# A change to a kernel

A Trainium2 kernel in raw Bass. Each change is traced through the code before it is run; then its result is given, and at the end why.

## The kernel

This version passes the check below. Parts that the changes do not touch are left out, as marked.

~~~python
import concourse.bass as bass
from concourse import mybir
from contextlib import ExitStack
def graph_and_experts(nc, x, src, dst, edge, gnn_w, gnn_b, diff_w, wr, br, wgate, bgate,
                      w1, w3, w2, coef, paths, ctrl, f1, f2, out):
    F32, BF16, I32 = mybir.dt.float32, mybir.dt.bfloat16, mybir.dt.int32
    ALU, ACT, AX = mybir.AluOpType, mybir.ActivationFunctionType, mybir.AxisListType
    P = 128
    N, D = x.shape
    H = N // P
    KC = D // P
    E = src.shape[0]
    T = E // P
    NP = coef.shape[0]
    U = 32
    NS = D // U
    G = wr.shape[1]
    EX = wgate.shape[1]
    HC = w2.shape[0] // P
    STEPS = diff_w.shape[0] - 1
    TG = 16
    NG = N // TG
    ES = ctrl.shape[1]
    FC = f2.shape[0] // P
    EQ = ES // FC
    FE = P // EQ
    PH = P // TG
    ROWQ = 4
    RQ = P // ROWQ
    EQX = EX // ROWQ
    QF = FC // EQ
    GR = 32 // TG
    NR = P // 32
    BLOCKS = [10, 14, 10]
    FIRST = [0, 10, 24]
    KEPT = [8, 6, 4]
    PT = 4
    PE_TILES = 8
    PT2 = [k - PT for k in KEPT]
    ROW_PATHS = -(-NP // 3)
    COL_PATHS = -(-NP // 6)
    assert NS ** 6 <= 2 ** 24
    LEAD, REST_LEAD = 6, 11
    NB = len(BLOCKS)
    QT = -(-PE_TILES // 4)
    BMAX = max(BLOCKS)
    LATE = FIRST[2]
    SLOTS = 12
    OWN_SLOTS, XN_SLOTS, PART_SLOTS = 5, 2, 3
    DR = 5
    BEHIND = 14
    DIRECT = [0, 2, 0]
    SUMS_LEAD = 8
    FREE_SLOTS = 2
    POOLED, POOLED_FROM = 3, 12
    assert KEPT[NB - 1] == PT
    SPLIT = 7
    KEPT_AT = BLOCKS[2] - KEPT[2] - (BLOCKS[2] - SPLIT)
    SPLIT_ROWS = 2
    OH_A, OH_B = 7, 9
    STEP_W = N + 2
    assert sum(BLOCKS) == T and STEPS == 3
    with ExitStack() as ctx:
        def sb(name, shape, dt=F32):
            return ctx.enter_context(nc.sbuf_tensor(name, shape, dt))
        def sem(name):
            return ctx.enter_context(nc.semaphore(name))
        psum = ctx.enter_context(nc.psum_tensor("psum", [P, 8 * 512], F32))
        bank = [psum[:, i * 512:(i + 1) * 512] for i in range(8)]
        def product_sums(room, n, k):
            b = room.bitcast(mybir.dt.uint8).rearrange("p (s e) -> p s e", e=4 * n)
            return b[:, bass.ds(k, 1), :].rearrange("p o e -> p (o e)").bitcast(F32)
        def path_sums(k):
            return product_sums(psum[:, 4 * 512:], PT * U, k)
        def more_sums(b, k):
            return product_sums(psum[:, 0:NS * PT2[b] * U], PT2[b] * U, k)
        def carve(base, dt_size=4):
            at = [0]
            flat = base
            def take(shape, dt=F32):
                n = 1
                for s in shape:
                    n *= s
                words = n if dt != BF16 else (n + 1) // 2
                v = flat[:, at[0]:at[0] + words]
                at[0] += words
                assert at[0] <= flat.shape[1], (at[0], flat.shape)
                if dt != F32:
                    v = v.bitcast(dt)
                names = "abcd"[:len(shape)]
                if len(shape) > 1:
                    v = v.rearrange(f"p ({' '.join(names)}) -> p {' '.join(names)}",
                                    **{c: s for c, s in zip(names, shape)})
                return v
            return take
        xs = sb("xs", [P, H, D])
        xn = sb("xn", [P, H, D])
        edges = sb("edges", [P, T, D])
        src_t = sb("src_t", [P, H, PE_TILES * P], BF16)
        xn_rows = nc.dram_tensor("xn_rows", [N, D], F32, kind="Internal").ap()
        big = sb("big", [P, (2 * BLOCKS[0] + BLOCKS[1] + BLOCKS[1] - KEPT[1]) * D + T * STEP_W // 2 + 2 * T + 3 * NP])
        prod = sb("prod", [P, OWN_SLOTS, BMAX, U])
        dst_oh = sb("dst_oh", [P, DR, N])
        xparts = sb("xparts", [P, 3, H, D], BF16)
        ident = sb("ident", [P, P])
        iota_w = sb("iota_w", [P, STEP_W], BF16)
        iota_b = iota_w[:, 0:N]
        node_id = sb("node_id", [P, H])
        zero_b = sb("zero_b", [P, P], BF16)
        tie = sb("tie", [P, P])
        take = carve(sb("row_room", [P, EQ + P // EQ + 2 * PH + GR + 2 * P])[:])
# ... lines 112 to 126 left out
        def extra_slots(room, n):
            return room[:, 0:n * BMAX * U].rearrange("p (s t u) -> p s t u", s=n, u=U)
# ... lines 129 to 131 left out
        for room, n in ((xparts[:].rearrange("p k h d -> p (k h d)").bitcast(F32), PART_SLOTS),
                        (src_t[:].rearrange("p h n -> p (h n)").bitcast(F32), SLOTS - OWN_SLOTS - XN_SLOTS - PART_SLOTS)):
            slots += [extra_slots(room, n)[:, i] for i in range(n)]
        def slot(n):
            return slots[n % SLOTS]
        def pooled(n):
            return n >= NP * (NB - 1) + POOLED_FROM
        def pool_sums_at(n):
            return max(0, n - NP * (NB - 1) - POOLED_FROM)
        def scaled_at(n):
            if pooled(n):
                return bank[n % 2][:, 0:BLOCKS[NB - 1] * U].rearrange("p (t u) -> p t u", u=U)
            return slot(n)[:, 0:BLOCKS[n // NP], :]
        def direct(b, p):
            return p < DIRECT[b]
        take = carve(big[:, :])
        w_sb = take([KC, D])
        w1_sb = take([KC, w1.shape[1]])
        w3_sb = take([KC, w3.shape[1]])
        w2_sb = take([HC, D])
        src_oh = take([T, N], BF16)
        take = carve(big[:, :])
        x1g = [take([BLOCKS[0], D]), take([BLOCKS[1], D])]
        late_sums = take([BLOCKS[1] - KEPT[1], D])
        sum_room = [take([BLOCKS[0], D]), late_sums]
        step_room = take([T * STEP_W], BF16)
        steps = step_room.rearrange("p (t n) -> p t n", n=STEP_W)
        dst_ohb = step_room[:, 0:T * N].rearrange("p (t n) -> p t n", n=N)
        idx_i = take([2, T], I32)
        path_i = take([NP, 3], I32)[0:1]
        kept_sums = [sum_room[0][:, 0:KEPT[0], :], x1g[1][:, 0:KEPT[1], :], sum_room[0][:, 0:KEPT[2], :]]
        rest_sums = [sum_room[0][:, KEPT[0]:, :], sum_room[1], sum_room[0][:, KEPT[2]:, :]]
        take = carve(x1g[1].rearrange("p t f -> p (t f)"))
        sum_parts = take([SPLIT, 3, D], BF16)
        late_rows = edges[:, LATE:T, :]
        late = late_rows.rearrange("p t f -> p (t f)")
        rows_of = [x1g[0], x1g[1], late_rows]
        def edges_of(b):
            lo = FIRST[b] if b < NB - 1 else 0
            return edges[:, lo:lo + BLOCKS[b], :]
        take = carve(late)
        xnT = take([KC, N])
        bias_b = take([D])
        eye = take([H, N])
        adj = take([H, N])
        cur = take([H, D])
# ... lines 178 to 186 left out
        take = carve(late)
# ... lines 188 to 192 left out
        src_b = take([T], BF16)
        ident_b = take([P], BF16)
        dw_b = take([STEPS + 1])
        route_bias = take([G + EX])
        tw_sb = take([H * EX])
        w_cat = take([KC, G + EX])
        take = carve(x1g[0].rearrange("p t f -> p (t f)"))
        f1_parts = [take([KC // 2, f1.shape[1]])]
        ctrl_sb = take([KC, ES])
        take = carve(edges[:, BLOCKS[0]:LATE, :].rearrange("p t f -> p (t f)"))
        f1_parts.append(take([KC // 2, f1.shape[1]]))
        f2_lo = take([6, D])
        f2_hi = carve(late)([FC - 6, D])
        take = carve(big[:, BLOCKS[0] * D:])
        xnT2 = take([KC, N])
        logit = take([P])
        top = take([PH])
        permT = take([P])
        permT_b = take([P], BF16)
        perm_r = take([H, FC, GR, EQ])
# ... lines 213 to 219 left out
        row_left = take([SPLIT_ROWS, H, D])
        def load_words(engine, lo, n):
            regs = [engine.alloc_register(f"{engine.engine.name}_word{load_words.made + i}") for i in range(n)]
            load_words.made += n
            engine.load(regs, path_w[0:1, lo:lo + n])
            return [engine.snap(r, donate=True, min_val=0, max_val=NS ** 6 - 1) for r in regs]
        load_words.made = 0
        def moved(engine, value, top):
            reg = engine.alloc_register(f"{engine.engine.name}_moved{load_words.made}")
            load_words.made += 1
            engine.reg_mov(reg, value)
            return engine.snap(reg, donate=True, min_val=0, max_val=top)
        def move_word(engine, words, i):
            words[i] = moved(engine, words[i], NS ** 6 - 1)
        def column(word, field):
            v = word
            if field:
                v = v // NS ** field
            if field < 5:
                v = v % NS
            return nc.s_assert_within(v, 0, NS - 1,
                                      skip_runtime_bounds_check_because="segment numbers are below the segments")
        def segment(ap, seg):
            b = ap.bitcast(mybir.dt.uint8).rearrange("p t (s u) -> p t s u", u=4 * U)
            return b[:, :, bass.ds(seg, 1), :].rearrange("p t o u -> p t (o u)").bitcast(mybir.dt.float32)
        def first_column(words, p):
            return column(words[p % ROW_PATHS], 2 * (p // ROW_PATHS))
        def out_column(words, p):
            return column(words[p % ROW_PATHS], 2 * (p // ROW_PATHS) + 1)
        def single_column(words, p):
            return column(words[p // 6], p % 6)
        def scatter_order(b):
            tiles = [FIRST[b] + i % BLOCKS[b] for i in range(KEPT[b], KEPT[b] + BLOCKS[b])]
            return [(FIRST[b] + i, t) for i, t in enumerate(tiles)]
        def tile_sums(b, t):
            i = t - FIRST[b]
            return kept_sums[b][:, i, :] if i < KEPT[b] else rest_sums[b][:, i - KEPT[b], :]
        def scatter_paths(b):
            n = BLOCKS[b - 1] if b else 0
            return [1 + i * (NP - 4) // n for i in range(n)]
        scatter_tile = {n: t for b in range(NB) for n, t in scatter_order(b)}
        split_tiles = [t for _, t in scatter_order(NB - 1)][BLOCKS[NB - 1] - SPLIT:]
        def gather_bank(t):
            return bank[(0, 1, 2, 4, 5, 6, 7, 3)[t % 8]]
        def sum_banks(b):
            return [4, 5, 6, 7] + list(range(PT2[b]))
        def banks_before(b):
            return sum(len(sum_banks(i)) for i in range(b))
        def rows_bank(q, h):
            return bank[(6, 7, 0, 1, 2, 3, 4, 5)[H * q + h]]
        def y_rows(i):
            k, r = divmod(i, NR)
            return yT[:, 2 * k:2 * k + 2].rearrange("p k c (h r n) -> p h (k c) r n", h=H, r=NR)[:, :, :, r, :]
        def f1_sb(kc):
            return f1_parts[kc // 2][:, kc % 2, :]
        def f2_sb(c):
            return f2_lo[:, c, :] if c < 6 else f2_hi[:, c - 6, :]
        x_in, idx_in, w_in, w1_in, w3_in, w2_in = (sem(n) for n in
                                                   ("x_in", "idx_in", "w_in", "w1_in", "w3_in", "w2_in"))
        edge_in = [sem(f"edge_in{b}") for b in range(NB)]
        ctrl_in, f1_in, f2_in, f2b_in, small_in, stored = (sem(n) for n in ("ctrl_in", "f1_in", "f2_in", "f2b_in", "small_in", "stored"))
        bias_in, path_in, packed = sem("bias_in"), sem("path_in"), sem("packed")
        made = sem("made")
# ... lines 283 to 302 left out
        mults, sums, psums = sem("mults"), sem("sums"), sem("psums")
        cleared = [sem(f"cleared{b}") for b in range(NB)]
        pool_sums = sem("pool_sums")
        block_out = sem("block_out")
        scattered, x3_ready = sem("scattered"), sem("x3_ready")
# ... lines 308 to 321 left out
        def by_vector(t):
            return t % 3 == 2
        def halves(ap):
            return ap.rearrange("(h p) f -> p h f", p=P)
        def rows(ap):
            return ap.rearrange("(c p) n -> p c n", p=P)
        edge_v = edge.rearrange("(p t) f -> p t f", p=P)
        @block.sync
        def _(sp):
            sp.dma_start(idx_i[:, 0], src.rearrange("(p t) -> p t", p=P)).then_inc(idx_in, 16)
            sp.dma_start(idx_i[:, 1], dst.rearrange("(p t) -> p t", p=P)).then_inc(idx_in, 16)
            sp.dma_start(xs[:], halves(x)).then_inc(x_in, 16)
            sp.dma_start(w_sb, rows(gnn_w)).then_inc(w_in, 16)
            sp.dma_start(bias_b, gnn_b.rearrange("(o n) -> o n", o=1).broadcast_to([P, D])).then_inc(bias_in, 16)
            sp.dma_start(dw_b, diff_w.rearrange("(o n) -> o n", o=1).broadcast_to([P, STEPS + 1])).then_inc(bias_in, 16)
            sp.dma_start(route_bias[:, 0:G], br.rearrange("(o n) -> o n", o=1).broadcast_to([P, G])).then_inc(small_in, 16)
            sp.dma_start(route_bias[:, G:], bgate.rearrange("(o n) -> o n", o=1).broadcast_to([P, EX])).then_inc(small_in, 16)
            sp.dma_start(w_cat[:, :, 0:G], rows(wr)).then_inc(small_in, 16)
            sp.dma_start(w_cat[:, :, G:], rows(wgate)).then_inc(small_in, 16)
            sp.dma_start(coef_b[:], coef.rearrange("(o n) -> o n", o=1).broadcast_to([P, NP])).then_inc(small_in, 16)
            sp.dma_start(path_i, paths.rearrange("(o n) k -> o n k", o=1)).then_inc(path_in, 16)
            sp.dma_start(w1_sb, rows(w1)).then_inc(w1_in, 16)
            sp.dma_start(w3_sb, rows(w3)).then_inc(w3_in, 16)
            sp.dma_start(w2_sb, rows(w2)).then_inc(w2_in, 16)
            for b in range(NB - 1):
                sp.dma_start(edges_of(b), edge_v[:, FIRST[b]:FIRST[b] + BLOCKS[b], :]).then_inc(edge_in[b], 16)
            for h in range(H):
                sp.wait_ge(xn_ready, H + h + 2)
                sp.dma_start(xn_rows[h * P:(h + 1) * P, :], xn[:, h, :]).then_inc(xn_out, 16)
            for i in range(BLOCKS[2] // 2):
                sp.wait_ge(mults, NP + 6 * i)
                sp.dma_start(edges_of(2)[:, 2 * i:2 * i + 2, :], edge_v[:, LATE + 2 * i:LATE + 2 * i + 2, :])\
                    .then_inc(edge_in[NB - 1], 16)
            sp.wait_ge(mults, NP * (NB - 1))
            sp.dma_start(ctrl_sb, rows(ctrl)).then_inc(ctrl_in, 16)
            w = f1.shape[1] // 2
            for i in range(2 * KC):
                sp.wait_ge(mults, NP * (NB - 1) + 4 + 5 * i)
                sp.dma_start(f1_sb(i // 2)[:, i % 2 * w:(i % 2 + 1) * w], rows(f1)[:, i // 2, i % 2 * w:(i % 2 + 1) * w])\
                    .then_inc(f1_in, 16)
            for i in range(0, 6, 2):
                sp.wait_ge(mults, NP * (NB - 1) + 44 + 3 * i)
                sp.dma_start(f2_lo[:, i:i + 2, :], rows(f2)[:, i:i + 2, :]).then_inc(f2_in, 16)
            sp.wait_ge(mults, NP * NB)
            sp.dma_start(f2_hi, rows(f2)[:, 6:FC, :]).then_inc(f2b_in, 16)
            for i, (h, lo, hi) in enumerate(((0, 0, D), (1, 0, D // 2), (1, D // 2, D))):
                sp.wait_ge(fin, i + 1)
                sp.dma_start(halves(out)[:, h, lo:hi], xs[:, h, lo:hi]).then_inc(stored, 16)
            sp.wait_ge(stored, 16 * 3)
        @block.gpsimd
        def _(pool):
            def eye_of(ap, base, made_at):
                pool.wait_ge(made, made_at)
                return nc.gpsimd.affine_select(out=ap, in_=ap, compare_op=ALU.not_equal, fill=1.0, base=base,
                                               pattern=[[-1, ap.shape[-1]]], channel_multiplier=1)
            nc.gpsimd.memset(ident[:], 0.0).then_inc(made, 1)
            nc.gpsimd.memset(ident_b, 0.0).then_inc(made, 1)
            nc.gpsimd.memset(eye, 0.0).then_inc(made, 1)
            nc.gpsimd.memset(zero_b[:], 0.0).then_inc(const, 1)
            nc.gpsimd.iota(iota_w[:], pattern=[[1, STEP_W]], base=0, channel_multiplier=0,
                           allow_small_or_imprecise_dtypes=True).then_inc(const, 1)
# ... lines 383 to 397 left out
            def gather_rows(b):
                if b == 0:
                    pool.wait_ge(xn_out, 16 * H)
                for i in range(0 if b else PE_TILES, BLOCKS[b]):
                    n = FIRST[b] + i - FIRST[1]
                    if n >= 4:
                        pool.wait_ge(mults, 3 * (n - 3))
                    nc.gpsimd.indirect_dma_start(
                        out=rows_of[b][:, i, :], out_offset=None, in_=xn_rows,
                        in_offset=bass.IndirectOffsetOnAxis(ap=idx_i[:, 0, FIRST[b] + i:FIRST[b] + i + 1], axis=0))\
                        .then_inc(row_in[b], 16)
            pool.wait_ge(cnt_ps, 1)
            nc.gpsimd.memset(rest_sums[0], 0.0).then_inc(cleared[0], 1)
            nc.gpsimd.memset(rest_sums[1][:, 4:, :], 0.0).then_inc(cleared[1], 1)
            pool.wait_ge(hid, HC // 2)
            nc.gpsimd.memset(select, 0.0).then_inc(made, 1)
            nc.gpsimd.iota(tie[:].rearrange("p (g t) -> p g t", t=TG), pattern=[[0, PH], [1, TG]], base=0,
                           channel_multiplier=0, allow_small_or_imprecise_dtypes=True).then_inc(sel_ready, 1)
            se_v = select.rearrange("k (c g e) -> k c g e", g=PH, e=EQ)
            for h in range(H):
                pool.wait_ge(made, 8 + h)
                nc.gpsimd.affine_select(out=se_v, in_=se_v, compare_op=ALU.not_equal, fill=1.0, base=-ES * h,
                                        pattern=[[-EQ, FC], [0, PH], [-1, EQ]], channel_multiplier=1)\
                    .then_inc(sel_ready if h else made, 1)
            gather_rows(0)
            gather_rows(1)
            gather_rows(2)
            pool.wait_ge(packed, 3)
            words = load_words(pool, 0, ROW_PATHS)
            def add_pooled(n):
                pool.wait_ge(mults, n + 1)
                if n == NP * (NB - 1) + POOLED_FROM:
                    pool.wait_ge(sums, n)
                else:
                    pool.wait_ge(pool_sums, pool_sums_at(n))
                v = segment(rest_sums[NB - 1][:, 0:POOLED, :], out_column(words, n % NP))
                nc.gpsimd.tensor_tensor(v, v, slot(n)[:, PT:PT + POOLED, :], ALU.add).then_inc(pool_sums, 1)
            for n in range(NP * (NB - 1) + POOLED_FROM, NP * NB):
                add_pooled(n)
        @block.scalar
        def _(act):
            def root_of_variance(n, h):
                act.wait_ge(var_ready, H * n + h + 1)
                scale = rinv2[:, h, :] if n == 1 else 1.0
                nc.scalar.activation(root[:, h:h + 1], mv[:, h, 1:2], ACT.Sqrt, bias=eps[:], scale=scale).then_inc(root_ready, 1)
            def normalise_first(n, of):
                act.wait_ge(centred, n)
                nc.scalar.activation(xn[:, 0, :], of[:, 0, :], ACT.Identity, bias=shift[:], scale=rstd[:, 0:1]).then_inc(xn_act, 1)
            def copy_xnT(stage, to, h):
                act.wait_ge(xnT_ps, (0, 2, 5)[stage] + h + 1)
                chunks = KC if stage == 0 or h == 0 else KC // 2
                nc.scalar.activation(to[:, 0:chunks, h * P:(h + 1) * P],
                                     bank[h][:, 0:chunks * P].rearrange("p (c n) -> p c n", n=P), ACT.Copy).then_inc(xnT_a, 1)
            act.wait_ge(const, 4)
            def copy_broadcast(lo, hi):
                for q in range(lo, hi):
                    n = min(4, PE_TILES - 4 * q) * P
                    act.wait_ge(bc_ps, q + 1)
                    nc.scalar.activation(src_bc[:, q * 512:q * 512 + n], bank[6 + q % 2][:, 0:n], ACT.Copy)\
                        .then_inc(bc_copied, 1)
            nc.scalar.activation(root[:, H:H + 1], eps[:], ACT.Sqrt)
            scalar_tiles = [t for t in range(T) if not by_vector(t)]
            def make_steps(lo, hi):
                for t in scalar_tiles[lo:hi]:
                    nc.scalar.activation(steps[:, t, :], iota_w[:], ACT.Sign, bias=idx_f[:, 2, t:t + 1], scale=-1.0)\
                        .then_inc(steps_a, 1)
# ... lines 464 to 502 left out
            def copy_gathered(t):
                act.wait_ge(gat_ps, t + 1)
                nc.scalar.activation(x1g[0][:, t, :], gather_bank(t), ACT.Copy).then_inc(gathered, 1)
            def one_hot(n):
                act.wait_ge(scattered, n - DR + 1)
                nc.scalar.activation(dst_oh[:, n % DR, :], dst_ohb[:, scatter_tile[n], :], ACT.Copy).then_inc(dst_made, 1)
            def scattered_at(n):
                b = max(i for i in range(NB) if FIRST[i] <= n)
                return NP * (b + 1) + scatter_paths(b + 1)[n - FIRST[b]]
            def scale(n):
                b, p = n // NP, n % NP
                if p == DIRECT[b]:
                    act.wait_ge(edge_in[b], 16 if b < NB - 1 else 16 * (BLOCKS[b] // 2))
                if b and (p % 6 == 0 or p == DIRECT[b]):
                    move_word(act, words, p // 6)
                if n == FREE_SLOTS:
                    act.wait_ge(xn_out, 16 * H)
                if n == FREE_SLOTS + XN_SLOTS:
                    act.wait_ge(part_r, 2 * H)
                if n == OWN_SLOTS + XN_SLOTS:
                    act.wait_ge(gat_ps, PE_TILES)
                if pooled(n):
                    if not pooled(n - 1):
                        act.wait_ge(block_out, banks_before(NB - 1))
                    act.wait_ge(mults, n - 1)
                elif n >= SLOTS:
                    act.wait_ge(psums, n + 1 - SLOTS)
                    act.wait_ge(sums, n + 1 - SLOTS)
                nc.scalar.activation(scaled_at(n),
                                     segment(edges_of(b), single_column(words, p)),
                                     ACT.Copy, scale=coef_b[:, p:p + 1]).then_inc(scaled, 1)
            def copy_sums(b, lo, hi):
                if b >= 2:
                    act.wait_ge(scattered, FIRST[b - 1])
                for i, q in enumerate(sum_banks(b)[lo:hi], lo):
                    act.wait_ge(psums, NP * (b + 1))
                    if i < PT:
                        nc.scalar.activation(
                            kept_sums[b][:, 0:PT, i * P:(i + 1) * P].rearrange("p t (k u) -> p k t u", u=U),
                            bank[q].rearrange("p (k t u) -> p k t u", t=PT, u=U), ACT.Copy).then_inc(block_out, 1)
                    else:
                        w = D // PT2[b]
                        nc.scalar.activation(
                            kept_sums[b][:, PT:KEPT[b], (i - PT) * w:(i - PT + 1) * w].rearrange("p t (k u) -> p k t u", u=U),
                            bank[q].rearrange("p (k t u) -> p k t u", t=PT2[b], u=U), ACT.Copy).then_inc(block_out, 1)
            act.wait_ge(small_in, 16 * 5)
            for n in range(FREE_SLOTS + XN_SLOTS):
                scale(n)
            for t in range(0, PE_TILES, 2):
                copy_gathered(t)
            for n in range(FREE_SLOTS + XN_SLOTS, NP * NB):
                b, p = n // NP, n % NP
                if b == 1 and p == SUMS_LEAD:
                    copy_sums(0, 0, 8)
                if b == 2 and p == 0:
                    act.wait_ge(scattered, FIRST[1])
                    for i in range(BLOCKS[b] - KEPT[b]):
                        nc.scalar.activation(rest_sums[b][:, i, :], zero_b[:, 0:1].broadcast_to([P, D]), ACT.Copy)\
                            .then_inc(cleared[b], 1)
                for m in range(DR, T - SPLIT):
                    if scattered_at(m - DR) + BEHIND == n:
                        one_hot(m)
                if not direct(b, p):
                    scale(n)
                if b == 2 and p == LEAD - 1:
                    copy_sums(1, 0, PT)
                if b == 2 and p == REST_LEAD - 1:
                    copy_sums(1, PT, 8)
            for m in range(DR, T - SPLIT):
                if scattered_at(m - DR) + BEHIND >= NP * NB:
                    one_hot(m)
            act.wait_ge(sums, NP * NB)
            act.wait_ge(pool_sums, NP - POOLED_FROM)
            act.wait_ge(scattered, FIRST[2])
            kept_banks = len(sum_banks(NB - 1))
            for i in range(SPLIT + 1):
                if i == KEPT_AT:
                    act.wait_ge(block_out, banks_before(NB))
                if i < SPLIT:
                    nc.scalar.activation(sum_parts[:, i, 0, :], tile_sums(NB - 1, split_tiles[i]), ACT.Copy).then_inc(hi_done, 1)
                if i:
                    act.wait_ge(left_done, i)
# ... lines 585 to 588 left out
            def keep_x3(h):
                if h:
                    act.wait_ge(xn_ready, 2 * H + 2)
                nc.scalar.activation(xs[:, h, :], bank[2 + h], ACT.Copy).then_inc(x3_ready, 1)
            root_of_variance(3, 0)
            normalise_first(2, psum[:, 2 * 512:4 * 512].rearrange("p (h d) -> p h d", h=H))
# ... lines 595 to 607 left out
            def keep_hidden(k):
                act.wait_ge(hidT_ps, k + 1)
                nc.scalar.activation(hid_bd[:, 8 * k:8 * k + 8, :].rearrange("p c n -> p (c n)"), bank[4 + k], ACT.Copy)\
                    .then_inc(bd_made, 1)
            keep_hidden(0)
            def row_high(q, h):
                act.wait_ge(rows_ps, H * q + h + 1)
                nc.scalar.activation(row_parts[:, q, h, 0, :], rows_bank(q, h), ACT.Copy).then_inc(rows_hi, 1)
            def row_middle(q, h):
                act.wait_ge(rows_left, H * q + h + 1)
                nc.scalar.activation(row_parts[:, q, h, 1, :], row_left[:, q, h, :], ACT.Copy).then_inc(rows_mid, 1)
            def keep_rows(q):
                act.wait_ge(rows_ps, H * q + 1)
                nc.scalar.activation(made_rows[:, q - SPLIT_ROWS, 0, :], rows_bank(q, 0), ACT.Copy).then_inc(rows_h0, 1)
# ... lines 622 to 633 left out
        def _(dve):
            links = [0]
            lns = [0]
            def link(ins):
                links[0] += 1
                ins.then_inc(chain, 1)
                dve.wait_ge(chain, links[0])
            def variance(h, of=xs[:]):
                link(nc.vector.bn_stats(out=stats[:, h, :], in_=of[:, h, :]))
                nc.vector.bn_aggr(out=mv[:, h, :], in_=stats[:, h, :]).then_inc(var_ready, 1)
            def inverse(h, by_rows):
                lns[0] += 1
                dve.wait_ge(root_ready, lns[0])
                link(nc.vector.reciprocal(rstd[:, h:h + 1], root[:, h:h + 1]))
                if by_rows:
                    link(nc.vector.tensor_tensor(rstd[:, h:h + 1], rstd[:, h:h + 1], rinv[:, h, :], ALU.mult))
            def normalise(h, of=xs[:], by_rows=False):
                inverse(h, by_rows)
                nc.vector.tensor_scalar(xn[:, h, :], of[:, h, :], mv[:, h, 0:1], rstd[:, h:h + 1],
                                        ALU.subtract, ALU.mult).then_inc(xn_ready, 1)
            def centre(by_rows=False):
                inverse(0, by_rows)
                nc.vector.scalar_tensor_tensor(out=shift[:], in0=mv[:, 0, 0:1], scalar=-1.0, in1=rstd[:, 0:1],
                                               op0=ALU.mult, op1=ALU.mult).then_inc(centred, 1)
            def copy_xnT(stage, to):
                dve.wait_ge(xnT_ps, (0, 2, 5)[stage] + 3)
                nc.vector.tensor_copy(to[:, KC // 2:, P:2 * P], bank[7][:, 0:KC // 2 * P].rearrange("p (c n) -> p c n", n=P))\
                    .then_inc(xnT_v, 1)
            def one_hots(lo, hi):
                for t in range(lo, hi):
                    nc.vector.tensor_scalar(src_oh[:, t, :], iota_b, idx_f[:, 0, t:t + 1], None, ALU.is_equal)\
                        .then_inc(onehot, 1)
                    if by_vector(t):
                        nc.vector.tensor_scalar(steps[:, t, :], iota_w[:], idx_f[:, 2, t:t + 1], None, ALU.is_le)\
                            .then_inc(steps_v, 1)
            def dst_one_hots(lo, hi):
                for t in range(lo, hi):
                    nc.vector.tensor_scalar(dst_ohb[:, t, :], iota_b, idx_f[:, 1, t:t + 1], None, ALU.is_equal)\
                        .then_inc(dst_hot, 1)
# ... lines 673 to 692 left out
            def src_one_hots(lo, hi):
                for q in range(lo, hi):
                    n = min(4, PE_TILES - 4 * q) * P
                    dve.wait_ge(bc_copied, q + 1)
                    for h in range(H):
                        nc.vector.tensor_scalar(src_t[:, h, q * 512:q * 512 + n], src_bc[:, q * 512:q * 512 + n],
                                                node_id[:, h:h + 1], None, ALU.is_equal).then_inc(src_made, 1)
# ... lines 700 to 746 left out
            R = H * (1 + G)
            sm = [0]
            def room(n):
                v = small[:, sm[0]:sm[0] + n]
                sm[0] += n
                return v
# ... lines 753 to 765 left out
            def pairs():
                return room(R * G * G).rearrange("p (r i j) -> p r i j", i=G, j=G)
# ... lines 768 to 804 left out
                def part(lo, n):
                    return path_w[:, lo:lo + n].rearrange("o (n k) -> o n k", k=1)
# ... lines 807 to 824 left out
            def hidden(c):
                dve.wait_ge(gated, c + 1)
                nc.vector.tensor_tensor(hT[:, c, :], gate[c % 2], bank[2 + c % 4][:, N:2 * N], ALU.mult).then_inc(hid, 1)
# ... lines 828 to 842 left out
            def fold(to, of, k):
                return nc.vector.tensor_reduce(to.rearrange("p (e o) -> p e o", o=1), of.rearrange("p (a e) -> p e a", e=k), AX.X,
                                               ALU.add)
            def count_runs(to, of, k):
                return nc.vector.tensor_reduce(to.rearrange("p (e o) -> p e o", o=1), of.rearrange("p (e a) -> p e a", e=k), AX.X,
                                               ALU.add)
# ... lines 849 to 874 left out
            for t in range(1, PE_TILES, 2):
                dve.wait_ge(gat_ps, t + 1)
                nc.vector.tensor_copy(x1g[0][:, t, :], gather_bank(t)).then_inc(gathered_odd, 1)
            dve.wait_ge(gathered_odd, PE_TILES // 2)
            words += [[None] * len(words[0]) for _ in range(1, NB)]
            def multiply(n):
# ... lines 881 to 886 left out
                if p == 0:
                    if b == 0:
                        dve.wait_ge(gathered, PE_TILES // 2)
                        dve.wait_ge(row_in[b], 16 * (tiles - PE_TILES))
                    else:
                        dve.wait_ge(row_in[b], 16 * tiles)
                    if direct(b, 0):
                        dve.wait_ge(edge_in[b], 16)
                v = slot(n)[:, 0:tiles, :]
                if direct(b, p):
                    if n >= SLOTS:
                        dve.wait_ge(psums, n + 1 - SLOTS)
                    i2 = single_column(words[b][ROW_PATHS:], p)
                    nc.vector.scalar_tensor_tensor(
                        out=v, in0=segment(xg[:, 0:tiles, :], first_column(words[b], p)), scalar=coef_b[:, p:p + 1],
                        in1=segment(edges_of(b), i2), op0=ALU.mult, op1=ALU.mult).then_inc(mults, 1)
                    return
                dve.wait_ge(scaled, sum(not direct(*divmod(m, NP)) for m in range(n + 1)))
                if pooled(n):
                    dve.wait_ge(psums, n + 1 - SLOTS)
                    dve.wait_ge(pool_sums, pool_sums_at(n + 1 - SLOTS))
                nc.vector.tensor_tensor(v, segment(xg[:, 0:tiles, :], first_column(words[b], p)), scaled_at(n), ALU.mult)\
                    .then_inc(mults, 1)
            def add(n):
                b, p = divmod(n, NP)
                if p == 0:
                    dve.wait_ge(mults, n + 1)
                    dve.wait_ge(cleared[b], (1, 2, BLOCKS[b] - KEPT[b])[b])
                if n:
                    dve.wait_ge(sums, n)
                skip = POOLED if pooled(n) else 0
                v = segment(rest_sums[b][:, skip:, :], out_column(words[b], p))
                nc.vector.tensor_tensor(v, v, slot(n)[:, KEPT[b] + skip:BLOCKS[b], :], ALU.add).then_inc(sums, 1)
            multiply(0)
            for n in range(NP * NB):
# ... lines 922 to 972 left out
            def row_rest(q, h):
                dve.wait_ge(rows_hi, H * q + h + 1)
                nc.vector.tensor_tensor(row_left[:, q, h, :], rows_bank(q, h), row_parts[:, q, h, 0, :], ALU.subtract)\
                    .then_inc(rows_left, 1)
            def row_low(q, h):
                dve.wait_ge(rows_mid, H * q + h + 1)
                nc.vector.tensor_tensor(row_parts[:, q, h, 2, :], row_left[:, q, h, :], row_parts[:, q, h, 1, :], ALU.subtract)\
                    .then_inc(rows_lo, 1)
            def keep_rows(q):
                dve.wait_ge(rows_ps, H * q + 2)
                nc.vector.tensor_copy(made_rows[:, q - SPLIT_ROWS, 1, :], rows_bank(q, 1)).then_inc(rows_h1, 1)
# ... lines 984 to 998 left out
        def _(pe):
            mm = nc.tensor.matmul
            def keep_warm(to, n):
                for _ in range(n):
                    mm(to[:, 0:N], zero_b[:], iota_b, start=True, stop=True)
# ... lines 1004 to 1017 left out
            def wait_xnT(stage, h, kc):
                if kc == 0:
                    pe.wait_ge(xnT_a, H * stage + h + 1)
                if stage and h and kc == KC // 2:
                    pe.wait_ge(xnT_v, stage)
# ... lines 1023 to 1026 left out
            def broadcast(q):
                if q >= 2:
                    pe.wait_ge(bc_copied, q - 1)
                for t in range(4 * q, min(4 * q + 4, PE_TILES)):
                    last = mm(bank[6 + q % 2][:, (t % 4) * P:(t % 4 + 1) * P], src_b[:, t:t + 1].broadcast_to([P, P]),
                              ident_b, start=True, stop=True)
                last.then_inc(bc_ps, 1)
            def count(lo, hi):
                for t in range(lo, hi):
                    pe.wait_ge(onehot, t + 1)
                    if by_vector(t):
                        pe.wait_ge(steps_v, sum(by_vector(i) for i in range(t + 1)))
                    else:
                        pe.wait_ge(steps_a, sum(not by_vector(i) for i in range(t + 1)))
                    for h in range(H):
                        last = mm(bank[4 + h][:, 0:STEP_W], src_oh[:, t, h * P:(h + 1) * P], steps[:, t, :],
                                  start=t == 0, stop=t == T - 1)
                if hi == T:
                    last.then_inc(cnt_ps, 1)
# ... lines 1046 to 1051 left out
            def project(h, lo, hi):
                for kc in range(lo, hi):
                    last = mm(bank[2 + h], xnT[:, kc, h * P:(h + 1) * P], w_sb[:, kc, :], start=kc == 0, stop=kc == KC - 1)
                if hi == KC:
                    last.then_inc(h_ps, 1)
            def square(to, left, right, done, ready):
                for h in range(H):
                    for c in range(H):
                        pe.wait_ge(ready, c + 1)
                        last = mm(to[:, h * N:(h + 1) * N], left[:, c, h * P:(h + 1) * P], right[:, c, :],
                                  start=c == 0, stop=c == H - 1)
                last.then_inc(done, 1)
# ... lines 1064 to 1130 left out
            def gather_part(t, h, k):
                last = mm(gather_bank(t), src_t[:, h, t * P:(t + 1) * P], xparts[:, k, h, :],
                          start=h == 0 and k == 0, stop=h == H - 1 and k == 2)
                if h == H - 1 and k == 2:
                    last.then_inc(gat_ps, 1)
            def scatter(b, n, t):
                if n == FIRST[b]:
                    pe.wait_ge(sums, NP * (b + 1))
                    if b == NB - 1:
                        pe.wait_ge(pool_sums, NP - POOLED_FROM)
                if t == FIRST[b] or n == 0:
                    pe.wait_ge(block_out, banks_before(b + 1))
                if n == 0:
                    for h in range(H):
                        mm(bank[2 + h], ident[:], xs[:, h, :], start=True, stop=False)
                pe.wait_ge(dst_made, n + 1)
                for h in range(H):
                    last = mm(bank[2 + h], dst_oh[:, n % DR, h * P:(h + 1) * P], tile_sums(b, t), start=False, stop=False)
                last.then_inc(scattered, 1)
            def scatter_split(i, h):
                pe.wait_ge(lo_done, i + 1)
                for k in range(3):
                    last = mm(bank[2 + h], dst_ohb[:, split_tiles[i], h * P:(h + 1) * P], sum_parts[:, i, k, :],
                              start=False, stop=i == SPLIT - 1 and k == 2)
                if i == SPLIT - 1:
                    last.then_inc(half_done, 1)
# ... lines 1157 to 1175 left out
            for b in range(NB):
# ... lines 1177 to 1181 left out
                for i, q in enumerate(sum_banks(b)):
                    if b:
                        pe.wait_ge(block_out, banks_before(b - 1) + i + 1)
                    mm(bank[q], zero_b[:], dst_ohb[:, 0:2, :].rearrange("p t n -> p (t n)"), start=True, stop=True)
                    for _ in range(2 if b else 0):
                        mm(bank[4][:, 0:N], zero_b[:], iota_b, start=False, stop=True, skip_group_check=True)
                for p in range(NP):
                    if b and p % 6 == 0:
                        move_word(pe, words, p // 6)
                    to = single_column(words, p)
                    pe.wait_ge(mults, NP * b + p + 1)
                    product = slot(NP * b + p)
                    last = mm(path_sums(to), ident[:], product[:, 0:PT].rearrange("p t u -> p (t u)"),
                              start=False, stop=True, skip_group_check=True)
                    if KEPT[b] > PT:
                        last = mm(more_sums(b, to), ident[:], product[:, PT:KEPT[b]].rearrange("p t u -> p (t u)"),
                                  start=False, stop=True, skip_group_check=True)
                    last.then_inc(psums, 1)
                    if KEPT[b] > PT and b and p % 2 and p < NP - 1:
                        mm(bank[4][:, 0:N], zero_b[:], iota_b, start=False, stop=True, skip_group_check=True)
                    if p in scatter_at:
                        scatter(b - 1, *scatters[scatter_at.index(p)])
            pe.wait_ge(sums, NP * NB)
            for n, t in scatter_order(NB - 1)[:BLOCKS[NB - 1] - SPLIT]:
                scatter(NB - 1, n, t)
# ... lines 1207 to 1252 left out
            def transpose_hidden(k):
                pe.wait_ge(hid_made, k + 1)
                for i in range(EQ):
                    last = nc.tensor.transpose(bank[4 + k][:, i * P:(i + 1) * P], hid_x[:, k, i, :], ident[:])
                last.then_inc(hidT_ps, 1)
            def hidden_in(k, i, lo, hi):
                for kc in range(lo, hi):
                    for j in range(2):
                        c = 8 * k + 2 * i + j
                        last = mm(bank[2 + k][64 * j:64 * j + 64, i * P:(i + 1) * P], yT[:, kc, c, :],
                                  f1_sb(kc)[:, c * P:(c + 1) * P], start=k > 0 and kc == 0, stop=k > 0 and kc == KC - 1, skip_group_check=True)
                return last
# ... lines 1265 to 1299 left out
def kernel(**inputs):
# ... lines 1301 to 1304 left out
    E, D, HID = a["L0_ffn_W1"].shape
# ... lines 1306 to 1316 left out
    args = [nc.dram_tensor(f"in_{k}", v.shape, mybir.dt.from_np(v.dtype), kind="ExternalInput").ap()
            for k, v in arrays.items()]
    out = nc.dram_tensor("out", a["x"].shape, mybir.dt.float32, kind="ExternalOutput").ap()
# ... lines 1320 to 1323 left out
~~~

## The check

Each version is built for the chip and then run in the instruction-level simulator with its race detector on. The run must end, and the outputs must be finite and agree with the reference within bounds. A version can fail by a data race, a semaphore race, a deadlock, NaN or inf, wrong values, a read of memory that it has not written, or a refusal by the build. The simulator fills memory that was never written with NaN and refuses most reads of bytes that still belong to an earlier tile. The race detector takes semaphore waits and drains, with what follows from them, as order. Queue order serves between TensorE's matmuls and transposes, except in the row-tile case below; on another engine it does not order a compute instruction's write after an earlier compute instruction's read, whatever the distance. It also counts as data races, when nothing orders them, two engines on one PSUM bank and 32-partition quadrant, reads included; two matmuls from different row tiles of one tiling mode into one bank and quadrant; and two Pool instructions in which different Q7 cores both read or both write the same 16 partitions, the cores being counted from each operand's start partition. A wait on an engine's compute instruction covers its earlier compute instructions. Most reads of SBUF or PSUM bytes last written under another tensor's name are refused, padding included.

## Change 1, to the kernel above

~~~diff
--- before.py
+++ after.py
@@ -31,30 +31,29 @@
     QF = FC // EQ
     GR = 32 // TG
     NR = P // 32
-    BLOCKS = [10, 14, 10]
-    FIRST = [0, 10, 24]
-    KEPT = [8, 6, 4]
+    BLOCKS = [10, 12, 12]
+    FIRST = [0, 10, 22]
+    KEPT = [8, 4, 4]
     PT = 4
     PE_TILES = 8
     PT2 = [k - PT for k in KEPT]
     ROW_PATHS = -(-NP // 3)
     COL_PATHS = -(-NP // 6)
     assert NS ** 6 <= 2 ** 24
-    LEAD, REST_LEAD = 6, 11
     NB = len(BLOCKS)
     QT = -(-PE_TILES // 4)
     BMAX = max(BLOCKS)
     LATE = FIRST[2]
-    SLOTS = 12
-    OWN_SLOTS, XN_SLOTS, PART_SLOTS = 5, 2, 3
+    SLOTS = 13
+    OWN_SLOTS, XN_SLOTS, PART_SLOTS = 5, 2, 4
     DR = 5
     BEHIND = 14
-    DIRECT = [0, 2, 0]
-    SUMS_LEAD = 8
+    DIRECT = [0, 2, 2]
+    SUMS_LEAD = [0, 8, 5]
+    POOLED = 4
+    assert KEPT[1] == KEPT[2] == PT
     FREE_SLOTS = 2
-    POOLED, POOLED_FROM = 3, 12
-    assert KEPT[NB - 1] == PT
-    SPLIT = 7
+    SPLIT = 8
     KEPT_AT = BLOCKS[2] - KEPT[2] - (BLOCKS[2] - SPLIT)
     SPLIT_ROWS = 2
     OH_A, OH_B = 7, 9
@@ -98,7 +97,7 @@
         edges = sb("edges", [P, T, D])
         src_t = sb("src_t", [P, H, PE_TILES * P], BF16)
         xn_rows = nc.dram_tensor("xn_rows", [N, D], F32, kind="Internal").ap()
-        big = sb("big", [P, (2 * BLOCKS[0] + BLOCKS[1] + BLOCKS[1] - KEPT[1]) * D + T * STEP_W // 2 + 2 * T + 3 * NP])
+        big = sb("big", [P, (BLOCKS[2] + BLOCKS[1] + BLOCKS[1] - KEPT[1] + BLOCKS[0]) * D + T * STEP_W // 2 + 2 * T + 3 * NP])
         prod = sb("prod", [P, OWN_SLOTS, BMAX, U])
         dst_oh = sb("dst_oh", [P, DR, N])
         xparts = sb("xparts", [P, 3, H, D], BF16)
@@ -135,12 +134,13 @@
         def slot(n):
             return slots[n % SLOTS]
         def pooled(n):
-            return n >= NP * (NB - 1) + POOLED_FROM
+            b, p = divmod(n, NP)
+            return b > 0 and p >= SUMS_LEAD[b]
         def pool_sums_at(n):
-            return max(0, n - NP * (NB - 1) - POOLED_FROM)
+            return sum(pooled(m) for m in range(n))
         def scaled_at(n):
             if pooled(n):
-                return bank[n % 2][:, 0:BLOCKS[NB - 1] * U].rearrange("p (t u) -> p t u", u=U)
+                return bank[n % 2][:, 0:BLOCKS[n // NP] * U].rearrange("p (t u) -> p t u", u=U)
             return slot(n)[:, 0:BLOCKS[n // NP], :]
         def direct(b, p):
             return p < DIRECT[b]
@@ -151,7 +151,8 @@
         w2_sb = take([HC, D])
         src_oh = take([T, N], BF16)
         take = carve(big[:, :])
-        x1g = [take([BLOCKS[0], D]), take([BLOCKS[1], D])]
+        late_edges = take([BLOCKS[2], D])
+        x1g = [late_edges[:, 0:BLOCKS[0], :], take([BLOCKS[1], D])]
         late_sums = take([BLOCKS[1] - KEPT[1], D])
         sum_room = [take([BLOCKS[0], D]), late_sums]
         step_room = take([T * STEP_W], BF16)
@@ -159,16 +160,15 @@
         dst_ohb = step_room[:, 0:T * N].rearrange("p (t n) -> p t n", n=N)
         idx_i = take([2, T], I32)
         path_i = take([NP, 3], I32)[0:1]
-        kept_sums = [sum_room[0][:, 0:KEPT[0], :], x1g[1][:, 0:KEPT[1], :], sum_room[0][:, 0:KEPT[2], :]]
-        rest_sums = [sum_room[0][:, KEPT[0]:, :], sum_room[1], sum_room[0][:, KEPT[2]:, :]]
+        kept_sums = [sum_room[0][:, 0:KEPT[0], :], x1g[1][:, 0:KEPT[1], :], late_edges[:, 0:KEPT[2], :]]
+        rest_sums = [sum_room[0][:, KEPT[0]:, :], sum_room[1], edges[:, 0:BLOCKS[2] - KEPT[2], :]]
         take = carve(x1g[1].rearrange("p t f -> p (t f)"))
         sum_parts = take([SPLIT, 3, D], BF16)
         late_rows = edges[:, LATE:T, :]
         late = late_rows.rearrange("p t f -> p (t f)")
         rows_of = [x1g[0], x1g[1], late_rows]
         def edges_of(b):
-            lo = FIRST[b] if b < NB - 1 else 0
-            return edges[:, lo:lo + BLOCKS[b], :]
+            return edges[:, FIRST[b]:FIRST[b] + BLOCKS[b], :] if b < NB - 1 else late_edges
         take = carve(late)
         xnT = take([KC, N])
         bias_b = take([D])
@@ -196,14 +196,15 @@
         route_bias = take([G + EX])
         tw_sb = take([H * EX])
         w_cat = take([KC, G + EX])
-        take = carve(x1g[0].rearrange("p t f -> p (t f)"))
+        take = carve(sum_room[0].rearrange("p t f -> p (t f)"))
         f1_parts = [take([KC // 2, f1.shape[1]])]
-        ctrl_sb = take([KC, ES])
+        f2_parts = [take([2, D])]
+        ctrl_sb = carve(edges[:, BLOCKS[2] - KEPT[2]:BLOCKS[0], :].rearrange("p t f -> p (t f)"))([KC, ES])
         take = carve(edges[:, BLOCKS[0]:LATE, :].rearrange("p t f -> p (t f)"))
         f1_parts.append(take([KC // 2, f1.shape[1]]))
-        f2_lo = take([6, D])
+        f2_parts.append(take([4, D]))
         f2_hi = carve(late)([FC - 6, D])
-        take = carve(big[:, BLOCKS[0] * D:])
+        take = carve(big[:, :])
         xnT2 = take([KC, N])
         logit = take([P])
         top = take([PH])
@@ -273,7 +274,7 @@
         def f1_sb(kc):
             return f1_parts[kc // 2][:, kc % 2, :]
         def f2_sb(c):
-            return f2_lo[:, c, :] if c < 6 else f2_hi[:, c - 6, :]
+            return f2_parts[0][:, c, :] if c < 2 else f2_parts[1][:, c - 2, :] if c < 6 else f2_hi[:, c - 6, :]
         x_in, idx_in, w_in, w1_in, w3_in, w2_in = (sem(n) for n in
                                                    ("x_in", "idx_in", "w_in", "w1_in", "w3_in", "w2_in"))
         edge_in = [sem(f"edge_in{b}") for b in range(NB)]
@@ -355,13 +356,14 @@
             sp.wait_ge(mults, NP * (NB - 1))
             sp.dma_start(ctrl_sb, rows(ctrl)).then_inc(ctrl_in, 16)
             w = f1.shape[1] // 2
+            sp.wait_ge(scattered, FIRST[1])
             for i in range(2 * KC):
                 sp.wait_ge(mults, NP * (NB - 1) + 4 + 5 * i)
                 sp.dma_start(f1_sb(i // 2)[:, i % 2 * w:(i % 2 + 1) * w], rows(f1)[:, i // 2, i % 2 * w:(i % 2 + 1) * w])\
                     .then_inc(f1_in, 16)
             for i in range(0, 6, 2):
                 sp.wait_ge(mults, NP * (NB - 1) + 44 + 3 * i)
-                sp.dma_start(f2_lo[:, i:i + 2, :], rows(f2)[:, i:i + 2, :]).then_inc(f2_in, 16)
+                sp.dma_start(f2_parts[0] if i == 0 else f2_parts[1][:, i - 2:i, :], rows(f2)[:, i:i + 2, :]).then_inc(f2_in, 16)
             sp.wait_ge(mults, NP * NB)
             sp.dma_start(f2_hi, rows(f2)[:, 6:FC, :]).then_inc(f2b_in, 16)
             for i, (h, lo, hi) in enumerate(((0, 0, D), (1, 0, D // 2), (1, D // 2, D))):
@@ -422,18 +424,24 @@
             gather_rows(0)
             gather_rows(1)
             gather_rows(2)
+            pool.wait_ge(mults, NP)
+            nc.gpsimd.memset(rest_sums[2], 0.0).then_inc(cleared[2], 1)
             pool.wait_ge(packed, 3)
-            words = load_words(pool, 0, ROW_PATHS)
+            words = [None, load_words(pool, 0, ROW_PATHS), [None] * ROW_PATHS]
             def add_pooled(n):
+                b, p = divmod(n, NP)
+                if words[b][p % ROW_PATHS] is None:
+                    words[b][p % ROW_PATHS] = moved(pool, words[b - 1][p % ROW_PATHS], NS ** 6 - 1)
                 pool.wait_ge(mults, n + 1)
-                if n == NP * (NB - 1) + POOLED_FROM:
+                if not pooled(n - 1):
                     pool.wait_ge(sums, n)
-                else:
+                if pool_sums_at(n):
                     pool.wait_ge(pool_sums, pool_sums_at(n))
-                v = segment(rest_sums[NB - 1][:, 0:POOLED, :], out_column(words, n % NP))
+                v = segment(rest_sums[b][:, 0:POOLED, :], out_column(words[b], p))
                 nc.gpsimd.tensor_tensor(v, v, slot(n)[:, PT:PT + POOLED, :], ALU.add).then_inc(pool_sums, 1)
-            for n in range(NP * (NB - 1) + POOLED_FROM, NP * NB):
-                add_pooled(n)
+            for n in range(NP * NB):
+                if pooled(n):
+                    add_pooled(n)
         @block.scalar
         def _(act):
             def root_of_variance(n, h):
@@ -523,11 +531,13 @@
                     act.wait_ge(gat_ps, PE_TILES)
                 if pooled(n):
                     if not pooled(n - 1):
-                        act.wait_ge(block_out, banks_before(NB - 1))
+                        act.wait_ge(block_out, banks_before(b))
                     act.wait_ge(mults, n - 1)
                 elif n >= SLOTS:
                     act.wait_ge(psums, n + 1 - SLOTS)
                     act.wait_ge(sums, n + 1 - SLOTS)
+                    if pool_sums_at(n + 1 - SLOTS):
+                        act.wait_ge(pool_sums, pool_sums_at(n + 1 - SLOTS))
                 nc.scalar.activation(scaled_at(n),
                                      segment(edges_of(b), single_column(words, p)),
                                      ACT.Copy, scale=coef_b[:, p:p + 1]).then_inc(scaled, 1)
@@ -552,27 +562,18 @@
                 copy_gathered(t)
             for n in range(FREE_SLOTS + XN_SLOTS, NP * NB):
                 b, p = n // NP, n % NP
-                if b == 1 and p == SUMS_LEAD:
-                    copy_sums(0, 0, 8)
-                if b == 2 and p == 0:
-                    act.wait_ge(scattered, FIRST[1])
-                    for i in range(BLOCKS[b] - KEPT[b]):
-                        nc.scalar.activation(rest_sums[b][:, i, :], zero_b[:, 0:1].broadcast_to([P, D]), ACT.Copy)\
-                            .then_inc(cleared[b], 1)
+                if b and p == SUMS_LEAD[b]:
+                    copy_sums(b - 1, 0, len(sum_banks(b - 1)))
                 for m in range(DR, T - SPLIT):
                     if scattered_at(m - DR) + BEHIND == n:
                         one_hot(m)
                 if not direct(b, p):
                     scale(n)
-                if b == 2 and p == LEAD - 1:
-                    copy_sums(1, 0, PT)
-                if b == 2 and p == REST_LEAD - 1:
-                    copy_sums(1, PT, 8)
             for m in range(DR, T - SPLIT):
                 if scattered_at(m - DR) + BEHIND >= NP * NB:
                     one_hot(m)
             act.wait_ge(sums, NP * NB)
-            act.wait_ge(pool_sums, NP - POOLED_FROM)
+            act.wait_ge(pool_sums, pool_sums_at(NP * NB))
             act.wait_ge(scattered, FIRST[2])
             kept_banks = len(sum_banks(NB - 1))
             for i in range(SPLIT + 1):
@@ -891,11 +892,13 @@
                     else:
                         dve.wait_ge(row_in[b], 16 * tiles)
                     if direct(b, 0):
-                        dve.wait_ge(edge_in[b], 16)
+                        dve.wait_ge(edge_in[b], 16 if b < NB - 1 else 16 * (BLOCKS[b] // 2))
                 v = slot(n)[:, 0:tiles, :]
                 if direct(b, p):
                     if n >= SLOTS:
                         dve.wait_ge(psums, n + 1 - SLOTS)
+                        if pool_sums_at(n + 1 - SLOTS):
+                            dve.wait_ge(pool_sums, pool_sums_at(n + 1 - SLOTS))
                     i2 = single_column(words[b][ROW_PATHS:], p)
                     nc.vector.scalar_tensor_tensor(
                         out=v, in0=segment(xg[:, 0:tiles, :], first_column(words[b], p)), scalar=coef_b[:, p:p + 1],
@@ -904,14 +907,15 @@
                 dve.wait_ge(scaled, sum(not direct(*divmod(m, NP)) for m in range(n + 1)))
                 if pooled(n):
                     dve.wait_ge(psums, n + 1 - SLOTS)
-                    dve.wait_ge(pool_sums, pool_sums_at(n + 1 - SLOTS))
+                    if pool_sums_at(n + 1 - SLOTS):
+                        dve.wait_ge(pool_sums, pool_sums_at(n + 1 - SLOTS))
                 nc.vector.tensor_tensor(v, segment(xg[:, 0:tiles, :], first_column(words[b], p)), scaled_at(n), ALU.mult)\
                     .then_inc(mults, 1)
             def add(n):
                 b, p = divmod(n, NP)
                 if p == 0:
                     dve.wait_ge(mults, n + 1)
-                    dve.wait_ge(cleared[b], (1, 2, BLOCKS[b] - KEPT[b])[b])
+                    dve.wait_ge(cleared[b], (1, 2, 1)[b])
                 if n:
                     dve.wait_ge(sums, n)
                 skip = POOLED if pooled(n) else 0
@@ -1136,8 +1140,8 @@
             def scatter(b, n, t):
                 if n == FIRST[b]:
                     pe.wait_ge(sums, NP * (b + 1))
-                    if b == NB - 1:
-                        pe.wait_ge(pool_sums, NP - POOLED_FROM)
+                    if b:
+                        pe.wait_ge(pool_sums, pool_sums_at(NP * (b + 1)))
                 if t == FIRST[b] or n == 0:
                     pe.wait_ge(block_out, banks_before(b + 1))
                 if n == 0:
@@ -1197,7 +1201,7 @@
                         last = mm(more_sums(b, to), ident[:], product[:, PT:KEPT[b]].rearrange("p t u -> p (t u)"),
                                   start=False, stop=True, skip_group_check=True)
                     last.then_inc(psums, 1)
-                    if KEPT[b] > PT and b and p % 2 and p < NP - 1:
+                    if b == 1 and p % 2 and p < NP - 1:
                         mm(bank[4][:, 0:N], zero_b[:], iota_b, start=False, stop=True, skip_group_check=True)
                     if p in scatter_at:
                         scatter(b - 1, *scatters[scatter_at.index(p)])
~~~

### Trace

1. The hunks in order.
   - Constants: BLOCKS [10,12,12], FIRST [0,10,22], KEPT [8,4,4], SLOTS 13 (PART_SLOTS 4), DIRECT [0,2,2], SUMS_LEAD a list, POOLED 4, SPLIT 8.
   - `big`: new size formula. `pooled`, `pool_sums_at` and `scaled_at` now cover blocks 1 and 2.
   - `late_edges` heads `big`, with `x1g[0]` inside it. `kept_sums[2]` and `edges_of(2)` move to `late_edges`; `rest_sums[2]` moves to edges 0:8.
   - `f1_parts[0]` and `f2_parts[0]` go to `sum_room[0]`, `ctrl_sb` to edges 8:10, and the `xnT2` carve to the start of `big`.
   - `f2_sb` is reindexed. SP waits on `scattered` and uses the new f2 destinations.
   - Pool clears `rest_sums[2]` and adds in two blocks with moved registers.
   - ACT: `block_out` and `pool_sums` waits, `copy_sums` placement, clears removed.
   - DVE: edge, `pool_sums` and `cleared` waits. PE: `pool_sums` wait in `scatter`, warm-up matmul only in block 1.

2. Sizes. The indexing gives D=512 and H=2, hence KC=4 and NS=16. A slot is 12·32 = 384 words. `xparts` is 3·2·512 bf16 = 1536 words, exactly 4 slots. `src_t` is 1024 words and its 13-5-2-4 = 2 slots take 768. `sum_parts` is 8·3·512 bf16 = 6144 words, exactly the 12 rows of `x1g[1]`. `big` keeps 42 rows (12+12+8+10, before 10+14+8+10), and `prod` shrinks, so SBUF does not grow.

3. Weight rooms. With FC=16 (QF 4, EQ 4, inferred from indices), f1 half plus two f2 rows is 4096+1024 = 5120 words, all of `sum_room[0]`. Edges 10:22 is 6144 words = 4096+4·512. `f2_hi` needs 10 rows of the 12 in late. `ctrl_sb` needs 256 of 1024. The DMA slices at i=2 and 4 are `f2_parts[1]` rows 0:2 and 2:4, matching `c - 2`.

4. Can f1 overwrite sums still being read? `sum_room[0]` holds block 0's kept and rest sums, read by `scatter(0, ...)` on PE. The added `sp.wait_ge(scattered, FIRST[1])` waits for all 10 tiles. Those run inside PE's block 1 loop, and the SP wait comes after mults 2NP, so it neither races nor locks. `f1_parts[1]` covers block 1's edges, finished by mults 2NP+4.

5. `late_edges`. Its DMA waits `mults` at NP+6i (i=0..5), after block 0's last read of `x1g[0]`. Rows 10:12 hold early weight data only. Readers: `scale` at p==2 waits 16·6 on `edge_in[2]`, and DVE's direct p=0 now waits the same 96. SP's last trigger, NP+30, needs only block 1, so no cycle arises. `kept_sums[2]` overwrites it after psums 3NP, when every edge read is done.

6. Is `rest_sums[2]` clear before the first add and after the last edge read? Pool waits mults NP before its memset. Each block 0 multiply waits for its `scaled`, so ACT's edge reads are done. DVE's `cleared[b]` wait is (1,2,1), and Pool now gives the single increment; ACT's eight are gone. `cleared[1]` keeps its pair, and `late_sums` stays at words 12288:16384, so the memset of rows 4: starts at 14336 as before.

7. Pooled adds. In block 1 at p=8 Pool waits `sums` NP+8, so DVE's full-width adds are finished. From there Pool owns rows 0:4 of the rest sums (slot rows 4:8) and DVE rows 4:8 (slot rows 8:12), disjoint. Pool chains through `pool_sums`. In block 2, p=5 waits `sums` 2NP+5. `scatter` at its first tile waits 0, NP-8 and 2NP-13 pool sums for b=0,1,2, so PE does not read early.

8. Slot reuse, period 13. Nonpooled `scale(n)` waits psums n-12, sums n-12 and the pooled count below n-12, which includes n-13. Direct and pooled DVE writes wait psums and `pool_sums` likewise; DVE's own earlier add is covered because later adds wait `sums`. Block 2's direct n=2NP reuses a block 1 pooled slot, so the added `pool_sums` wait is needed and present.

9. PSUM banks. `sum_banks(1)` and `sum_banks(2)` are [4,5,6,7], so no path sum touches banks 0 and 1 after block 0. At NP+8 ACT copies all eight block 0 banks and then waits block_out 8, so banks 0 and 1 are free. Pooled `scale(n)` waits mults n-1: multiply n-2 has left bank n%2 while n-1 reads the other. The Trainium skill's PSUM page has any two engines on one bank and quadrant collide, reads included; this alternation avoids that. The multiply takes one PSUM input, which is legal. For b=2 the wait is 12 = 8+4, after `copy_sums(1, 0, 4)`. With PT2=0 the `w = D // PT2[b]` branch is not entered (i<4), and `more_sums` is guarded.

10. Could the new `copy_sums` place deadlock? PE's block 2 zeroing waits block_out 9..12, from ACT at 2NP+5. Before that ACT scales 2NP+2..2NP+4, needing psums at most 2NP-8. PE gives these in block 1. The copy waits psums 2NP, which needs only block 1 products. `x1g[1]` is no longer read then. One-hots run to m=25, and 10+12+4 = 26 unsplit scatters match; m-DR reaches 20, below 22.

11. Split tail. Block 2's order is tiles 4..11,0..3; four are direct matmuls and eight are split. KEPT_AT = 12-4-4 = 4 is the first kept tile, where ACT waits for all `block_out`. `sum_parts` overwrites `kept_sums[1]` only after scattered 22.

12. Registers. Pool's block 2 words are made by `moved` at first use, and block 1 words are not used afterwards. DVE's direct path in block 2 needs `words[2][ROW_PATHS]`, filled in the unprinted part of `multiply`; block 1 already uses the same form. That line cannot be checked.

13. The `xnT2` carve now starts 5120 words lower. Its unprinted members decide whether it reaches word 16384, where f1 lies. The larger members (xnT2 1024, yT about 4096, row_parts about 3072, made_rows and row_left about 2048 each, hidden buffers about 2048) come to around 14300 words, below it. `xnT2` itself lands on `kept_sums[2]`, read before the x3 it is made from. Some of the remaining sizes are not shown.

14. Weighing. No printed line gives a fault. The riskiest new access is SP's early f1 load over `sum_room[0]`, closed by `sp.wait_ge(scattered, FIRST[1])`; next are the alternating PSUM banks in block 1, closed by `act.wait_ge(mults, n - 1)`. The residual doubt is the unprinted carve and `multiply` lines. The forecast is a pass.

Verdict before the run: it passes the check (chance of passing: 77 in 100).

### Result

The version passed the check.

## Why change 1 passed

A near version failed with a semaphore race:

~~~text
SemaphoreRace: DVE (I-6471) waits for semaphore $108 edge_in2 >= 16, which can be met by SP (I-74) (incremented it to 16) and also by SP (I-84) (incremented it to 96): on hardware the wait may pass after either.
~~~

From that version to this one:

~~~diff
--- before.py
+++ after.py
@@ -893,5 +893,5 @@
                         dve.wait_ge(row_in[b], 16 * tiles)
                     if direct(b, 0):
-                        dve.wait_ge(edge_in[b], 16)
+                        dve.wait_ge(edge_in[b], 16 if b < NB - 1 else 16 * (BLOCKS[b] // 2))
                 v = slot(n)[:, 0:tiles, :]
                 if direct(b, p):
~~~

The place that could most easily have broken is DVE's first read of block 2's edges. `DIRECT = [0, 2, 2]` makes paths 0 and 1 of block 2 direct, so DVE itself reads `late_edges` through `edges_of(b)`. In the kernel before, `DIRECT[2]` was 0. DVE's wait `dve.wait_ge(edge_in[b], 16)` was then never reached for block 2, and ACT waited the full `16 * (BLOCKS[b] // 2)`.

SP fills `late_edges` with six DMAs of two tiles, `range(BLOCKS[2] // 2)`, all raising `edge_in[NB - 1]` by 16, so the last brings it to 96. Blocks 0 and 1 have one DMA each, so 16 is exact there.

The near version kept 16. Its message names that wait: edge_in2 >= 16 can be met by I-74 (to 16) and by I-84 (to 96). This version waits `16 if b < NB - 1 else 16 * (BLOCKS[b] // 2)`, which is 96, reached only when all six have landed.

That either increment can meet the wait comes from the message; it is a race because the later DMA's increment is ordered neither after the wait nor after the increment that the wait counted. The Trainium skill's DMA page adds that two DMAs in flight on one semaphore can fill each other's count, so 16 would not even prove the first two tiles landed. Stale tiles in DVE's product on a chip are possible from that; not run.

The trace in hindsight. Step 5 decided it: it counted six DMAs, 96, and saw "DVE's direct p=0 now waits the same 96". It treated this as data arrival and did not ask whether several increments could meet a lower wait, which is the near version's fault. Step 14 ranked the f1 load and the PSUM banks above it.

One count in step 6 is false: the clears taken from ACT were six, not eight, since `BLOCKS[b] - KEPT[b]` was 10 - 4 in the kernel before; its conclusion on `cleared` does not rest on that count.

Step 13 rested on left-out carve members and approximate sizes; step 12 on the unprinted part of `multiply`. The pass settles both doubts for the simulator: no overlap there gave a race or wrong values, and the block 2 words were available to DVE.

To carry over. When a change gives another engine its first read of a buffer filled by several DMAs on one semaphore, and the later increments are ordered neither after its wait nor after the earlier ones, check that its wait equals the sum of all their increments, here 6 × 16 = 96, and not the count that suited single-DMA blocks.
